# A change to a kernel

A Trainium2 kernel in Tile for eight cores. Each change is traced through the code before it is run; then its result is given, and at the end why.

## The inputs

From the reference program:

~~~python
kernel_name = 'mk_seq_preln_d1_jaxref_r8_93ebb0'
_drawn_inputs = setup_float32
def setup_float32(seed: int=0):
    np.random.seed(seed)
    _w = jnp.asarray
    def _L0_attn_setup():
        import jax, jax.numpy as jnp
        import numpy as np
        from jax import lax
        N_EMBD = 128
        N_HEAD = 16
        HEAD_DIM = N_EMBD // N_HEAD
        EPS = 1e-06
        B, T = (4, 256)
        def _feature_map(x):
            return jax.nn.elu(x) + 1.0
        key = jax.random.key(0)
        ks = jax.random.split(key, 5)
        scale = 1.0 / np.sqrt(N_EMBD)
        return {'x': jax.random.normal(ks[0], (B, T, N_EMBD), jnp.float32), 'W_attn': jax.random.normal(ks[1], (N_EMBD, 3 * N_EMBD), jnp.float32) * scale, 'b_attn': jax.random.normal(ks[2], (3 * N_EMBD,), jnp.float32) * 0.01, 'W_proj': jax.random.normal(ks[3], (N_EMBD, N_EMBD), jnp.float32) * scale, 'b_proj': jax.random.normal(ks[4], (N_EMBD,), jnp.float32) * 0.01}
    _L0_attn_in = _L0_attn_setup()
    def _L0_ffn_setup():
        import jax, jax.numpy as jnp
        import numpy as np
        B, S, D = (4, 256, 128)
        EXP = 4
        H = EXP * D
        E = 8
        TOP_K = 2
        key = jax.random.key(0)
        ks = jax.random.split(key, 8)
        scale1 = 1.0 / np.sqrt(D)
        scale2 = 1.0 / np.sqrt(H)
        x = jax.random.normal(ks[0], (B, S, D), dtype=jnp.float32)
        W1 = jax.random.uniform(ks[1], (E, D, H), jnp.float32, -scale1, scale1)
        b1 = jax.random.uniform(ks[2], (E, H), jnp.float32, -scale1, scale1)
        W2 = jax.random.uniform(ks[3], (E, H, D), jnp.float32, -scale2, scale2)
        b2 = jax.random.uniform(ks[4], (E, D), jnp.float32, -scale2, scale2)
        Wr = jax.random.uniform(ks[5], (D, E), jnp.float32, -scale1, scale1)
        br = jax.random.uniform(ks[6], (E,), jnp.float32, -scale1, scale1)
        return {'input_emb': x, 'W1': W1, 'b1': b1, 'W2': W2, 'b2': b2, 'Wr': Wr, 'br': br}
    _L0_ffn_in = _L0_ffn_setup()
    _d = {'L0_attn_x': _L0_attn_in['x'], 'L0_attn_W_attn': _L0_attn_in['W_attn'], 'L0_attn_b_attn': _L0_attn_in['b_attn'], 'L0_attn_W_proj': _L0_attn_in['W_proj'], 'L0_attn_b_proj': _L0_attn_in['b_proj'], 'L0_ffn_W1': _L0_ffn_in['W1'], 'L0_ffn_b1': _L0_ffn_in['b1'], 'L0_ffn_W2': _L0_ffn_in['W2'], 'L0_ffn_b2': _L0_ffn_in['b2'], 'L0_ffn_Wr': _L0_ffn_in['Wr'], 'L0_ffn_br': _L0_ffn_in['br']}
    _x0 = _d['L0_attn_x']
    _d['L0_attn_x'] = jax.random.normal(jax.random.fold_in(jax.random.key(0), 1), (16, 256, 128), dtype=_x0.dtype)
    del _x0
    return _d
def setup_float32(seed=0):
    import zlib
    import numpy as np
    out = dict(_drawn_inputs(seed))
    spreads = {}
    factors = {'L0_attn_b_attn': 3.594, 'L0_attn_b_proj': 3.761, 'L0_ffn_b1': 3.826, 'L0_ffn_b2': 3.225}
    for name, (base, spread) in spreads.items():
        noise = np.random.default_rng([zlib.crc32(name.encode()), seed]).standard_normal(out[name].shape)
        drawn = base * np.exp(spread * noise) if base else spread * noise
        out[name] = jnp.asarray(drawn.astype(out[name].dtype))
    for name, factor in factors.items():
        out[name] = (out[name] * factor).astype(out[name].dtype)
    return out
def setup_inputs():
    return {k: jnp.asarray(v).astype(jnp.bfloat16) for k, v in setup_float32(0).items()}
~~~

## The kernel

This version passes the check below.

~~~python
import ml_dtypes
import numpy as np
from concourse import bass, mybir
from concourse.libnrt import (
    CoreAddress,
    get_dma_mask_from_physical,
    logical_to_physical_core_id,
)
BF = mybir.dt.bfloat16
F32 = mybir.dt.float32
ACT = mybir.ActivationFunctionType
ALU = mybir.AluOpType
AX = mybir.AxisListType
RANKS = ("core_a", "core_b", "hbm")
C_ID, C_TRI, C_BLK, C_ONE, C_M64, C_RM = 0, 128, 256, 384, 512, 576
C_END = 580
def input_shard_spec():
    return {"L0_attn_x": (RANKS, None, None)}
def _consts():
    c = np.zeros((128, C_END), np.float32)
    p = np.arange(128)
    c[:, C_ID:C_ID + 128] = np.eye(128)
    c[:, C_TRI:C_TRI + 128] = p[:, None] <= p[None, :]
    c[:, C_BLK:C_BLK + 128] = (p[:, None] // 8) == (p[None, :] // 8)
    c[:, C_ONE:C_ONE + 128] = 1.0
    c[:, C_M64:C_M64 + 64] = (p[:, None] % 64) <= np.arange(64)[None, :]
    c[:, C_RM:C_RM + 4] = ((p[:, None] % 32) // 8) == np.arange(4)[None, :]
    return c.astype(ml_dtypes.bfloat16)
def kernel(tc, ins, outs):
    nc = tc.nc
    out = outs[0]
    x = ins["L0_attn_x"]
    PE, V, S, G = nc.tensor, nc.vector, nc.scalar, nc.gpsimd
    with (
        tc.tile_pool(name="w", bufs=1) as wp,
        tc.tile_pool(name="act", bufs=2) as ap,
        tc.tile_pool(name="hp", bufs=4) as hp,
        tc.tile_pool(name="psg", bufs=3, space=bass.MemoryType.PSUM) as psg,
        tc.tile_pool(name="pss", bufs=2, space=bass.MemoryType.PSUM) as pss,
        tc.tile_pool(name="psy", bufs=3, space=bass.MemoryType.PSUM) as psy,
    ):
        xs = [wp.tile([128, 2, 128], BF, name=f"xs{b}") for b in range(2)]
        cst = wp.tile([128, C_END], BF, name="cst")
        wat = wp.tile([128, 384], BF, name="wat")
        wpr = wp.tile([128, 128], BF, name="wpr")
        wr = wp.tile([128, 8], BF, name="wr")
        w1 = [wp.tile([128, 512], BF, name=f"w1_{e}") for e in range(8)]
        w2 = [wp.tile([128, 4, 128], BF, name=f"w2_{e}") for e in range(8)]
        brow = wp.tile([2, 384], BF, name="brow")
        bprow = wp.tile([1, 128], BF, name="bprow")
        brr = wp.tile([1, 8], BF, name="brr")
        b1r = wp.tile([32, 128], BF, name="b1r")
        b2r = wp.tile([8, 128], BF, name="b2r")
        b1t = wp.tile([128, 32], F32, name="b1t")
        eps5 = wp.tile([128, 1], F32, name="eps5")
        eps6 = wp.tile([128, 1], F32, name="eps6")
        neg1 = wp.tile([128, 1], F32, name="neg1")
        one2 = wp.tile([2, 256], BF, name="one2")
        every = wp.tile([128, 8, 4, 128], BF, name="every")
        res = [wp.tile([128, 2, 128], BF, name=f"res{b}") for b in range(2)]
        table = nc.inline_tensor(_consts(), name="own_consts")
        V.memset(eps5[:], 1e-5)
        V.memset(eps6[:], 1e-6)
        V.memset(neg1[:], -1.0)
        V.memset(one2[:], 1.0)
        V.memset(brow[:], 1.0)
        warm = ap.tile([128, 1], F32, name="warm")
        S.activation(warm[:], eps5[:], ACT.Ln, bias=eps5[:])
        for b in range(2):
            nc.sync.dma_start(out=xs[b][:], in_=x[b].rearrange("(n p) d -> p n d", p=128))
        nc.scalar.dma_start(out=cst[:], in_=table[:])
        nc.scalar.dma_start(out=wat[:], in_=ins["L0_attn_W_attn"][:, :])
        nc.gpsimd.dma_start(out=brow[0:1, :], in_=ins["L0_attn_b_attn"].rearrange("(o n) -> o n", o=1))
        nc.gpsimd.dma_start(out=bprow[:], in_=ins["L0_attn_b_proj"].rearrange("(o n) -> o n", o=1))
        nc.sync.dma_start(out=wpr[:], in_=ins["L0_attn_W_proj"][:, :])
        nc.gpsimd.dma_start(out=wr[:], in_=ins["L0_ffn_Wr"][:, :])
        nc.gpsimd.dma_start(out=brr[:], in_=ins["L0_ffn_br"].rearrange("(o n) -> o n", o=1))
        nc.gpsimd.dma_start(out=b1r[:], in_=ins["L0_ffn_b1"].rearrange("e (c p) -> (e c) p", p=128))
        nc.gpsimd.dma_start(out=b2r[:], in_=ins["L0_ffn_b2"][:, :])
        for e in range(8):
            nc.sync.dma_start(out=w1[e][:], in_=ins["L0_ffn_W1"][e])
            nc.sync.dma_start(out=w2[e][:], in_=ins["L0_ffn_W2"][e].rearrange("(c p) d -> p c d", p=128))
        G.memset(every[:], 0.0)
        ident = cst[:, C_ID:C_ID + 128]
        tri = cst[:, C_TRI:C_TRI + 128]
        blk = cst[:, C_BLK:C_BLK + 128]
        ones = cst[:, C_ONE:C_ONE + 128]
        m64 = cst[:, C_M64:C_M64 + 64]
        def layernorm(src, dst, b, tag):
            st = ap.tile([128, 2, 6], F32, name=f"st{tag}")
            mv = ap.tile([128, 2, 2], F32, name=f"mv{tag}")
            ln = ap.tile([128, 2], F32, name=f"ln{tag}")
            rs = ap.tile([128, 2], F32, name=f"rs{tag}")
            for n in range(2):
                V.bn_stats(out=st[:, n, :], in_=src[:, n, :])
                V.bn_aggr(out=mv[:, n, :], in_=st[:, n, :])
            S.activation(ln[:], mv[:, :, 1], ACT.Ln, bias=eps5[:])
            S.activation(rs[:], ln[:], ACT.Exp, scale=-0.5)
            for n in range(2):
                V.tensor_scalar(dst[:, n, :], src[:, n, :], mv[:, n, 0:1], rs[:, n:n + 1], ALU.subtract, ALU.mult)
        def transpose2(src, dst):
            tp = psg.tile([128, 256], BF, name="tp", tag="g")
            for n in range(2):
                PE.transpose(tp[:, n * 128:(n + 1) * 128], src[:, n, :], ident)
            S.activation(dst[:], tp[:], ACT.Copy)
        b1p = psg.tile([128, 32], BF, name="b1p", tag="g")
        PE.transpose(b1p[:], b1r[:], cst[0:32, C_ID:C_ID + 32])
        V.tensor_copy(b1t[:], b1p[:])
        state = {}
        def attention(b):
            xn = ap.tile([128, 2, 128], BF, name="xn")
            layernorm(xs[b], xn, b, "a")
            xt = ap.tile([128, 256], BF, name="xt")
            transpose2(xn, xt)
            def feature(ps, dst, shape, name):
                ex = ap.tile(shape, F32, name=name)
                S.activation(ex[:], ps, ACT.Exp, bias=neg1[:])
                V.scalar_tensor_tensor(dst, ex[:], 1.0, ps, ALU.min, ALU.max)
            qk = psg.tile([128, 512], F32, name="qk", tag="g")
            for j in range(2):
                o = qk[:, j * 256:(j + 1) * 256]
                PE.matmul(o, brow[:, j * 128:(j + 1) * 128], one2[:], start=True, stop=False)
                PE.matmul(o, wat[:, j * 128:(j + 1) * 128], xt[:], start=False, stop=True)
            qkf = ap.tile([128, 512], BF, name="qkf")
            feature(qk[:], qkf[:], [128, 512], "qke")
            qf, kf = qkf[:, 0:256], qkf[:, 256:512]
            kv = psg.tile([128, 2, 256], F32, name="kv", tag="g")
            for n in range(2):
                PE.matmul(kv[:, n, :], one2[:, 0:128], brow[:, 128:384], start=True, stop=False)
                PE.matmul(kv[:, n, :], xt[:, n * 128:(n + 1) * 128], wat[:, 128:384], start=False, stop=True)
            kt = ap.tile([128, 2, 128], BF, name="kt")
            feature(kv[:, :, 0:128], kt[:], [128, 2, 128], "kte")
            vt = ap.tile([128, 2, 128], BF, name="vt")
            vm = ap.tile([128, 2, 4, 128], BF, name="vm")
            G.memset(vm[:], 0.0)
            V.tensor_scalar(vt[:], kv[:, :, 128:256], 1.0, None, ALU.subtract)
            for n in range(2):
                src = kv[:, n, 128:256].rearrange("p (g r j) -> p r g j", g=4, r=4)
                for r in range(4):
                    dst = vm[:, n, r, :].rearrange("p (g r j) -> p r g j", g=4, r=4)
                    G.tensor_copy(dst[:, r], vt[:, n, :].rearrange("p (g r j) -> p r g j", g=4, r=4)[:, r])
            qm = ap.tile([128, 4, 256], BF, name="qm")
            for r in range(4):
                V.tensor_scalar(qm[:, r, :], qf, cst[:, C_RM + r:C_RM + r + 1], None, ALU.mult)
            sc = ap.tile([128, 4, 2, 4, 64], BF, name="sc")
            for g in range(4):
                ps = pss.tile([128, 512], F32, name="ps", tag="s")
                for n in range(2):
                    for c in range(2):
                        t0 = n * 128 + c * 64
                        PE.matmul(
                            ps[64 * c:64 * c + 64, n * 256:(n + 1) * 256],
                            kf[32 * g:32 * g + 32, t0:t0 + 64],
                            qm[32 * g:32 * g + 32, :, t0:t0 + 64],
                            start=True, stop=True, skip_group_check=True,
                            tile_position=(32 * g, 64 * c),
                        )
                V.tensor_tensor(
                    sc[:, g].rearrange("p n r t -> p (n r) t"),
                    ps[:].rearrange("p (a t) -> p a t", t=64),
                    m64.unsqueeze(1).broadcast_to([128, 8, 64]),
                    ALU.mult,
                )
            cd = psg.tile([128, 512], F32, name="cd", tag="g")
            cum, den = cd[:, 0:256], cd[:, 256:512]
            PE.matmul(cum[:, 0:128], kt[:, 0, :], tri, start=True, stop=True)
            PE.matmul(cum[:, 128:256], kt[:, 0, :], ones, start=True, stop=False)
            PE.matmul(cum[:, 128:256], kt[:, 1, :], tri, start=False, stop=True)
            qc = ap.tile([128, 256], BF, name="qc")
            V.tensor_tensor(qc[:], cum, qf, ALU.mult)
            PE.matmul(den, blk, qc[:], start=True, stop=True)
            dl = ap.tile([128, 256], F32, name="dl")
            rd = ap.tile([128, 256], F32, name="rd")
            S.activation(dl[:], den, ACT.Ln, bias=eps6[:])
            S.activation(rd[:], dl[:], ACT.Exp, scale=-1.0)
            sp = psg.tile([128, 3, 128], F32, name="sp", tag="g")
            PE.matmul(sp[:, 0, :], kt[0:64, 0, :], vt[0:64, 0, :], start=True, stop=True)
            PE.matmul(sp[:, 1, :], kt[:, 0, :], vt[:, 0, :], start=True, stop=True)
            PE.matmul(sp[:, 2, :], kt[:, 0, :], vt[:, 0, :], start=True, stop=False)
            PE.matmul(sp[:, 2, :], kt[0:64, 1, :], vt[0:64, 1, :], start=False, stop=True)
            stt = ap.tile([128, 3, 128], BF, name="stt")
            V.tensor_tensor(stt[:], sp[:], blk.unsqueeze(1).broadcast_to([128, 3, 128]), ALU.mult)
            yn = ap.tile([128, 256], BF, name="yn")
            ynv = yn[:].rearrange("p (n c t) -> p c n t", n=2, c=2)
            rdv = rd[:].rearrange("p (n c t) -> p c n t", n=2, c=2)
            for c in range(2):
                yp = psy.tile([128, 2, 64], F32, name="yp", tag="y")
                for n in range(2):
                    ch = 2 * n + c
                    if ch:
                        PE.matmul(yp[:, n, :], stt[:, ch - 1, :], qf[:, ch * 64:ch * 64 + 64],
                                  start=(n == (0 if c else 1)), stop=False, skip_group_check=True)
                for n in range(2):
                    ch = 2 * n + c
                    for g in range(4):
                        for r in range(4):
                            PE.matmul(
                                yp[32 * g:32 * g + 32, n, :],
                                vm[64 * c:64 * c + 64, n, r, 32 * g:32 * g + 32],
                                sc[64 * c:64 * c + 64, g, n, r, :],
                                start=False, stop=(r == 3), skip_group_check=True,
                                tile_position=(64 * c, 32 * g),
                            )
                V.tensor_tensor(ynv[:, c], yp[:], rdv[:, c], ALU.mult)
            xp = psg.tile([128, 2, 128], F32, name="xp", tag="g")
            for n in range(2):
                PE.matmul(xp[:, n, :], one2[0:1, 0:128], bprow[:], start=True, stop=False)
                PE.matmul(xp[:, n, :], ident, xs[b][:, n, :], start=False, stop=False)
                PE.matmul(xp[:, n, :], yn[:, n * 128:(n + 1) * 128], wpr[:], start=False, stop=True)
            x1 = ap.tile([128, 2, 128], F32, name="x1")
            V.tensor_copy(x1[:], xp[:])
            xn2 = ap.tile([128, 2, 128], BF, name="xn2")
            layernorm(x1, xn2, b, "b")
            xt2 = ap.tile([128, 256], BF, name="xt2")
            transpose2(xn2, xt2)
            lg = psg.tile([128, 2, 8], F32, name="lg", tag="g")
            for n in range(2):
                PE.matmul(lg[:, n, :], one2[0:1, 0:128], brr[:], start=True, stop=False)
                PE.matmul(lg[:, n, :], xt2[:, n * 128:(n + 1) * 128], wr[:], start=False, stop=True)
            m8 = ap.tile([128, 2, 8], F32, name="m8")
            df = ap.tile([128, 2, 8], F32, name="df")
            mk = ap.tile([128, 2, 8], F32, name="mk")
            r8 = ap.tile([128, 2, 8], F32, name="r8")
            rb = ap.tile([128, 2, 8], BF, name="rb")
            sm = ap.tile([128, 2], F32, name="sm")
            for n in range(2):
                V.max(m8[:, n, :], lg[:, n, :])
            V.tensor_tensor(df[:], lg[:], m8[:, :, 0:1].broadcast_to([128, 2, 8]), ALU.subtract)
            V.tensor_tensor(mk[:], lg[:], m8[:, :, 1:2].broadcast_to([128, 2, 8]), ALU.is_ge)
            S.activation(df[:], df[:], ACT.Exp)
            V.tensor_tensor(mk[:], mk[:], df[:], ALU.mult)
            V.tensor_reduce(sm[:], mk[:], AX.X, ALU.add)
            V.reciprocal(sm[:], sm[:])
            V.tensor_tensor(r8[:], mk[:], sm[:].unsqueeze(2).broadcast_to([128, 2, 8]), ALU.mult)
            V.tensor_copy(rb[:], r8[:])
            rtp = psg.tile([8, 256], BF, name="rtp", tag="g")
            for n in range(2):
                PE.transpose(rtp[:, n * 128:(n + 1) * 128], rb[:, n, :], ident)
            rt = ap.tile([8, 256], BF, name="rt")
            V.tensor_copy(rt[:], rtp[:])
            bp = psg.tile([128, 2, 128], F32, name="bp", tag="g")
            for n in range(2):
                PE.matmul(bp[:, n, :], rt[:, n * 128:(n + 1) * 128], b2r[:], start=True, stop=True)
            acc = ap.tile([128, 2, 128], F32, name="acc")
            V.tensor_tensor(acc[:], bp[:], x1[:], ALU.add)
            state[b] = (xt2, r8, acc)
        def moe(b):
            xt2, r8, acc = state[b]
            for e in range(8):
                ht = hp.tile([128, 4, 256], BF, name="ht")
                for c2 in range(2):
                    hps = psg.tile([128, 2, 256], F32, name="hps", tag="g")
                    for k in range(2):
                        c = 2 * c2 + k
                        PE.matmul(hps[:, k, :], w1[e][:, c * 128:(c + 1) * 128], xt2[:], start=True, stop=True)
                        bias = b1t[:, e * 4 + c:e * 4 + c + 1]
                        if c == 3:
                            V.tensor_scalar(ht[:, c, :], hps[:, k, :], bias, 0.0, ALU.add, ALU.max)
                        else:
                            S.activation(ht[:, c, :], hps[:, k, :], ACT.Relu, bias=bias)
                yo = psy.tile([128, 2, 128], F32, name="yo", tag="y")
                for n in range(2):
                    for c in range(4):
                        PE.matmul(yo[:, n, :], ht[:, c, n * 128:(n + 1) * 128], w2[e][:, c, :],
                                  start=(c == 0), stop=(c == 3))
                    dst = res[b] if e == 7 else acc
                    V.scalar_tensor_tensor(dst[:, n, :], yo[:, n, :], r8[:, n, e:e + 1], acc[:, n, :],
                                           ALU.mult, ALU.add)
        def send(b, cc, recv):
            for arm in tc.SwitchCoreId([mybir.EngineType.Pool], n=128):
                r = arm.logical % 8
                if r == 0:
                    cc.wait_entry_barrier(synchronizes=[])
                    cc.wait_inc(recv, 4 * 8 + 3 * 16, acquire=[every[:, :, 2 * b:2 * b + 2, :]])
                else:
                    dst = logical_to_physical_core_id(arm.logical - r, arm.node_id_4)
                    to = CoreAddress.from_physical(dst)
                    cc.remote_dma(
                        every[:, r, 2 * b:2 * b + 2, :], res[b][:], remote_sem=recv,
                        pid=to.pnc, routing_id=to.rid,
                        dma_engine_mask=get_dma_mask_from_physical(arm.pa.phys, dst),
                    )
        outv = out.rearrange("(r b) (n p) d -> b p r n d", r=8, p=128)
        attention(0)
        attention(1)
        with tc.collective(replica_groups=[list(range(8))], shared_outs=[every[:]], sems=2) as cc:
            for b in range(2):
                moe(b)
                send(b, cc, cc.sems[b])
                nc.sync.dma_start(out=outv[b, :, 0], in_=res[b][:])
                for r in range(1, 8):
                    eng = nc.sync if r % 2 else nc.scalar
                    eng.dma_start(out=outv[b, :, r], in_=every[:, r, 2 * b:2 * b + 2, :])
~~~

## The check

Each version is built for the chip and then run in the instruction-level simulator with its race detector on. The run must end, and the outputs must be finite and agree with the reference within bounds. A version can fail by a data race, a semaphore race, a deadlock, NaN or inf, wrong values, a read of memory that it has not written, or a refusal by the build. The simulator fills memory that was never written with NaN and refuses most reads of bytes that still belong to an earlier tile. Tile gives a tile its slot at its first write; tiles of one tag take their slots in the order in which the code first writes them, while other ready work may be reordered; a deadlock over slots is found when the kernel is built.

## Change 1, to the kernel above

~~~diff
--- before.py
+++ after.py
@@ -12,18 +12,20 @@
 ALU = mybir.AluOpType
 AX = mybir.AxisListType
 RANKS = ("core_a", "core_b", "hbm")
-C_ID, C_TRI, C_BLK, C_ONE, C_M64, C_RM = 0, 128, 256, 384, 512, 576
-C_END = 580
+C_ID, C_TRI, C_BLK, C_ONE, C_M64, C_NEG, C_RM = 0, 128, 256, 384, 512, 576, 640
+C_END = 644
 def input_shard_spec():
     return {"L0_attn_x": (RANKS, None, None)}
 def _consts():
     c = np.zeros((128, C_END), np.float32)
     p = np.arange(128)
+    t64 = np.arange(64)
     c[:, C_ID:C_ID + 128] = np.eye(128)
     c[:, C_TRI:C_TRI + 128] = p[:, None] <= p[None, :]
     c[:, C_BLK:C_BLK + 128] = (p[:, None] // 8) == (p[None, :] // 8)
     c[:, C_ONE:C_ONE + 128] = 1.0
-    c[:, C_M64:C_M64 + 64] = (p[:, None] % 64) <= np.arange(64)[None, :]
+    c[:, C_M64:C_M64 + 64] = (p[:, None] % 64) <= t64[None, :]
+    c[:, C_NEG:C_NEG + 64] = np.where((p[:, None] % 64) <= t64[None, :], 0.0, -1e38)
     c[:, C_RM:C_RM + 4] = ((p[:, None] % 32) // 8) == np.arange(4)[None, :]
     return c.astype(ml_dtypes.bfloat16)
 def kernel(tc, ins, outs):
@@ -36,57 +38,80 @@
         tc.tile_pool(name="act", bufs=2) as ap,
         tc.tile_pool(name="hp", bufs=4) as hp,
         tc.tile_pool(name="psg", bufs=3, space=bass.MemoryType.PSUM) as psg,
-        tc.tile_pool(name="pss", bufs=2, space=bass.MemoryType.PSUM) as pss,
-        tc.tile_pool(name="psy", bufs=3, space=bass.MemoryType.PSUM) as psy,
+        tc.tile_pool(name="psh", bufs=3, space=bass.MemoryType.PSUM) as psh,
+        tc.tile_pool(name="psy", bufs=2, space=bass.MemoryType.PSUM) as psy,
     ):
+        S.preload_act_table_set("natural_log_exp_and_others")
         xs = [wp.tile([128, 2, 128], BF, name=f"xs{b}") for b in range(2)]
         cst = wp.tile([128, C_END], BF, name="cst")
         wat = wp.tile([128, 384], BF, name="wat")
         wpr = wp.tile([128, 128], BF, name="wpr")
+        wr0 = wp.tile([128, 8], BF, name="wr0")
+        wrb = wp.tile([128, 8], BF, name="wrb")
         wr = wp.tile([128, 8], BF, name="wr")
-        w1 = [wp.tile([128, 512], BF, name=f"w1_{e}") for e in range(8)]
-        w2 = [wp.tile([128, 4, 128], BF, name=f"w2_{e}") for e in range(8)]
+        w1r = [wp.tile([128, 4, 512], BF, name=f"w1r{h}") for h in range(2)]
+        w1b = [wp.tile([128, 4, 512], BF, name=f"w1b{h}") for h in range(2)]
+        w1 = [wp.tile([128, 4, 128], BF, name=f"w1_{e}") for e in range(8)]
+        w2 = [wp.tile([128, 4, 4, 128], BF, name=f"w2_{h}") for h in range(2)]
         brow = wp.tile([2, 384], BF, name="brow")
         bprow = wp.tile([1, 128], BF, name="bprow")
-        brr = wp.tile([1, 8], BF, name="brr")
-        b1r = wp.tile([32, 128], BF, name="b1r")
         b2r = wp.tile([8, 128], BF, name="b2r")
-        b1t = wp.tile([128, 32], F32, name="b1t")
         eps5 = wp.tile([128, 1], F32, name="eps5")
         eps6 = wp.tile([128, 1], F32, name="eps6")
         neg1 = wp.tile([128, 1], F32, name="neg1")
         one2 = wp.tile([2, 256], BF, name="one2")
+        xn2s = [wp.tile([128, 2, 128], BF, name=f"xn2_{b}") for b in range(2)]
+        vms = [wp.tile([128, 2, 4, 128], BF, name=f"vm{b}") for b in range(2)]
         every = wp.tile([128, 8, 4, 128], BF, name="every")
         res = [wp.tile([128, 2, 128], BF, name=f"res{b}") for b in range(2)]
         table = nc.inline_tensor(_consts(), name="own_consts")
+        W1, W2 = ins["L0_ffn_W1"], ins["L0_ffn_W2"]
+        V.memset(brow[:], 1.0)
         V.memset(eps5[:], 1e-5)
         V.memset(eps6[:], 1e-6)
         V.memset(neg1[:], -1.0)
         V.memset(one2[:], 1.0)
-        V.memset(brow[:], 1.0)
-        warm = ap.tile([128, 1], F32, name="warm")
-        S.activation(warm[:], eps5[:], ACT.Ln, bias=eps5[:])
+        for h in range(2):
+            V.memset(w1b[h][96:128], 0.0)
+        V.memset(wrb[:], 0.0)
+        def row(ap1, n):
+            return ap1.rearrange("(o n) -> o n", o=1)
         for b in range(2):
-            nc.sync.dma_start(out=xs[b][:], in_=x[b].rearrange("(n p) d -> p n d", p=128))
+            nc.sync.dma_start(out=xs[b][:], in_=x[b].rearrange("(p n) d -> p n d", n=2))
         nc.scalar.dma_start(out=cst[:], in_=table[:])
         nc.scalar.dma_start(out=wat[:], in_=ins["L0_attn_W_attn"][:, :])
-        nc.gpsimd.dma_start(out=brow[0:1, :], in_=ins["L0_attn_b_attn"].rearrange("(o n) -> o n", o=1))
-        nc.gpsimd.dma_start(out=bprow[:], in_=ins["L0_attn_b_proj"].rearrange("(o n) -> o n", o=1))
+        nc.scalar.dma_start(out=brow[0:1, :], in_=row(ins["L0_attn_b_attn"], 384))
+        nc.scalar.dma_start(out=bprow[:], in_=row(ins["L0_attn_b_proj"], 128))
         nc.sync.dma_start(out=wpr[:], in_=ins["L0_attn_W_proj"][:, :])
-        nc.gpsimd.dma_start(out=wr[:], in_=ins["L0_ffn_Wr"][:, :])
-        nc.gpsimd.dma_start(out=brr[:], in_=ins["L0_ffn_br"].rearrange("(o n) -> o n", o=1))
-        nc.gpsimd.dma_start(out=b1r[:], in_=ins["L0_ffn_b1"].rearrange("e (c p) -> (e c) p", p=128))
+        for h in range(2):
+            es = slice(4 * h, 4 * h + 4)
+            nc.sync.dma_start(out=w1r[h][0:127], in_=W1[es, 0:127].rearrange("e p f -> p e f"))
+            nc.sync.dma_start(out=w1b[h][0:127], in_=W1[es, 127:128].rearrange("e p f -> p e f").broadcast_to([127, 4, 512]))
+            if h == 0:
+                nc.sync.dma_start(out=w1r[0][127:128], in_=ins["L0_ffn_b1"][0:4].rearrange("(o e) f -> o e f", o=1))
+                nc.sync.dma_start(out=w1r[1][127:128], in_=ins["L0_ffn_b1"][4:8].rearrange("(o e) f -> o e f", o=1))
+            nc.sync.dma_start(out=w2[h][:].rearrange("p e c d -> p e (c d)"),
+                              in_=W2[es].rearrange("e (p c) d -> p e (c d)", c=4))
+        nc.gpsimd.dma_start(out=wr0[0:127], in_=ins["L0_ffn_Wr"][0:127, :])
+        nc.gpsimd.dma_start(out=wr0[127:128], in_=row(ins["L0_ffn_br"], 8))
+        nc.gpsimd.dma_start(out=wrb[0:127], in_=ins["L0_ffn_Wr"][127:128, :].broadcast_to([127, 8]))
         nc.gpsimd.dma_start(out=b2r[:], in_=ins["L0_ffn_b2"][:, :])
-        for e in range(8):
-            nc.sync.dma_start(out=w1[e][:], in_=ins["L0_ffn_W1"][e])
-            nc.sync.dma_start(out=w2[e][:], in_=ins["L0_ffn_W2"][e].rearrange("(c p) d -> p c d", p=128))
-        G.memset(every[:], 0.0)
+        for b in range(2):
+            G.memset(vms[b][:], 0.0)
+            G.memset(xn2s[b][:, :, 127:128], 1.0)
+        G.tensor_tensor(wr[:], wr0[:], wrb[:], ALU.subtract)
+        V.memset(every[:], 0.0)
+        def fix_w1(e):
+            h, k = divmod(e, 4)
+            v = "p (q c) -> p c q"
+            G.tensor_tensor(w1[e][:], w1r[h][:, k].rearrange(v, c=4), w1b[h][:, k].rearrange(v, c=4), ALU.subtract)
         ident = cst[:, C_ID:C_ID + 128]
         tri = cst[:, C_TRI:C_TRI + 128]
         blk = cst[:, C_BLK:C_BLK + 128]
         ones = cst[:, C_ONE:C_ONE + 128]
         m64 = cst[:, C_M64:C_M64 + 64]
-        def layernorm(src, dst, b, tag):
+        neg = cst[:, C_NEG:C_NEG + 64]
+        def layernorm(src, dst, tag, w):
             st = ap.tile([128, 2, 6], F32, name=f"st{tag}")
             mv = ap.tile([128, 2, 2], F32, name=f"mv{tag}")
             ln = ap.tile([128, 2], F32, name=f"ln{tag}")
@@ -94,57 +119,63 @@
             for n in range(2):
                 V.bn_stats(out=st[:, n, :], in_=src[:, n, :])
                 V.bn_aggr(out=mv[:, n, :], in_=st[:, n, :])
+            yield
             S.activation(ln[:], mv[:, :, 1], ACT.Ln, bias=eps5[:])
             S.activation(rs[:], ln[:], ACT.Exp, scale=-0.5)
-            for n in range(2):
-                V.tensor_scalar(dst[:, n, :], src[:, n, :], mv[:, n, 0:1], rs[:, n:n + 1], ALU.subtract, ALU.mult)
-        def transpose2(src, dst):
-            tp = psg.tile([128, 256], BF, name="tp", tag="g")
-            for n in range(2):
-                PE.transpose(tp[:, n * 128:(n + 1) * 128], src[:, n, :], ident)
-            S.activation(dst[:], tp[:], ACT.Copy)
-        b1p = psg.tile([128, 32], BF, name="b1p", tag="g")
-        PE.transpose(b1p[:], b1r[:], cst[0:32, C_ID:C_ID + 32])
-        V.tensor_copy(b1t[:], b1p[:])
+            yield
+            for n in range(2):
+                V.tensor_scalar(dst[:, n, 0:w], src[:, n, 0:w], mv[:, n, 0:1], rs[:, n:n + 1], ALU.subtract, ALU.mult)
+            yield
         state = {}
         def attention(b):
             xn = ap.tile([128, 2, 128], BF, name="xn")
-            layernorm(xs[b], xn, b, "a")
+            yield from layernorm(xs[b], xn, "a", 128)
             xt = ap.tile([128, 256], BF, name="xt")
-            transpose2(xn, xt)
-            def feature(ps, dst, shape, name):
-                ex = ap.tile(shape, F32, name=name)
-                S.activation(ex[:], ps, ACT.Exp, bias=neg1[:])
-                V.scalar_tensor_tensor(dst, ex[:], 1.0, ps, ALU.min, ALU.max)
+            tp = psg.tile([128, 256], BF, name="tp", tag="g")
+            for n in range(2):
+                PE.transpose(tp[:, n * 128:(n + 1) * 128], xn[:, n, :], ident)
+            S.activation(xt[:].rearrange("d (p n) -> d n p", n=2), tp[:].rearrange("d (n p) -> d n p", n=2), ACT.Copy)
+            yield
             qk = psg.tile([128, 512], F32, name="qk", tag="g")
             for j in range(2):
                 o = qk[:, j * 256:(j + 1) * 256]
                 PE.matmul(o, brow[:, j * 128:(j + 1) * 128], one2[:], start=True, stop=False)
                 PE.matmul(o, wat[:, j * 128:(j + 1) * 128], xt[:], start=False, stop=True)
+            qke = ap.tile([128, 512], F32, name="qke")
+            S.activation(qke[:], qk[:], ACT.Exp, bias=neg1[:])
+            yield
+            vp = psg.tile([128, 2, 128], F32, name="vp", tag="g")
+            for n in range(2):
+                PE.matmul(vp[:, n, :], one2[0:1, 0:128], brow[0:1, 256:384], start=True, stop=False)
+                PE.matmul(vp[:, n, :], xt[:, n * 128:(n + 1) * 128], wat[:, 256:384], start=False, stop=True)
+            vt = ap.tile([128, 2, 128], BF, name="vt")
+            vm = vms[b]
+            S.activation(vt[:], vp[:], ACT.Copy)
+            for r in range(4):
+                v = "p n (g r j) -> p r n g j"
+                vs = vt[:].rearrange(v, g=4, r=4)[:, r]
+                vd = vm[:, :, r, :].rearrange(v, g=4, r=4)[:, r]
+                G.tensor_copy(vd, vs)
             qkf = ap.tile([128, 512], BF, name="qkf")
-            feature(qk[:], qkf[:], [128, 512], "qke")
             qf, kf = qkf[:, 0:256], qkf[:, 256:512]
-            kv = psg.tile([128, 2, 256], F32, name="kv", tag="g")
-            for n in range(2):
-                PE.matmul(kv[:, n, :], one2[:, 0:128], brow[:, 128:384], start=True, stop=False)
-                PE.matmul(kv[:, n, :], xt[:, n * 128:(n + 1) * 128], wat[:, 128:384], start=False, stop=True)
+            V.scalar_tensor_tensor(qkf[:], qke[:], 1.0, qk[:], ALU.min, ALU.max)
+            yield
+            ktp = psg.tile([128, 2, 128], BF, name="ktp", tag="g")
+            for n in range(2):
+                PE.transpose(ktp[:, n, :], kf[:, n * 128:(n + 1) * 128], ident)
             kt = ap.tile([128, 2, 128], BF, name="kt")
-            feature(kv[:, :, 0:128], kt[:], [128, 2, 128], "kte")
-            vt = ap.tile([128, 2, 128], BF, name="vt")
-            vm = ap.tile([128, 2, 4, 128], BF, name="vm")
-            G.memset(vm[:], 0.0)
-            V.tensor_scalar(vt[:], kv[:, :, 128:256], 1.0, None, ALU.subtract)
-            for n in range(2):
-                src = kv[:, n, 128:256].rearrange("p (g r j) -> p r g j", g=4, r=4)
-                for r in range(4):
-                    dst = vm[:, n, r, :].rearrange("p (g r j) -> p r g j", g=4, r=4)
-                    G.tensor_copy(dst[:, r], vt[:, n, :].rearrange("p (g r j) -> p r g j", g=4, r=4)[:, r])
+            S.activation(kt[:], ktp[:], ACT.Copy)
             qm = ap.tile([128, 4, 256], BF, name="qm")
             for r in range(4):
                 V.tensor_scalar(qm[:, r, :], qf, cst[:, C_RM + r:C_RM + r + 1], None, ALU.mult)
+            yield
             sc = ap.tile([128, 4, 2, 4, 64], BF, name="sc")
-            for g in range(4):
-                ps = pss.tile([128, 512], F32, name="ps", tag="s")
+            def scores(g):
+                ps = psh.tile([128, 512], F32, name="ps", tag="h")
+                on_act = g % 2 == 0
+                if on_act:
+                    PE.matmul(ps[:], ident, neg.unsqueeze(1).broadcast_to([128, 8, 64]),
+                              start=True, stop=False, skip_group_check=True)
                 for n in range(2):
                     for c in range(2):
                         t0 = n * 128 + c * 64
@@ -152,15 +183,21 @@
                             ps[64 * c:64 * c + 64, n * 256:(n + 1) * 256],
                             kf[32 * g:32 * g + 32, t0:t0 + 64],
                             qm[32 * g:32 * g + 32, :, t0:t0 + 64],
-                            start=True, stop=True, skip_group_check=True,
+                            start=not on_act, stop=True, skip_group_check=True,
                             tile_position=(32 * g, 64 * c),
                         )
-                V.tensor_tensor(
-                    sc[:, g].rearrange("p n r t -> p (n r) t"),
-                    ps[:].rearrange("p (a t) -> p a t", t=64),
-                    m64.unsqueeze(1).broadcast_to([128, 8, 64]),
-                    ALU.mult,
-                )
+                if on_act:
+                    S.activation(sc[:, g].rearrange("p n r t -> p (n r t)"), ps[:], ACT.Relu)
+                else:
+                    V.tensor_tensor(
+                        sc[:, g].rearrange("p n r t -> p (n r) t"),
+                        ps[:].rearrange("p (a t) -> p a t", t=64),
+                        m64.unsqueeze(1).broadcast_to([128, 8, 64]),
+                        ALU.mult,
+                    )
+            scores(0)
+            scores(1)
+            yield
             cd = psg.tile([128, 512], F32, name="cd", tag="g")
             cum, den = cd[:, 0:256], cd[:, 256:512]
             PE.matmul(cum[:, 0:128], kt[:, 0, :], tri, start=True, stop=True)
@@ -168,11 +205,17 @@
             PE.matmul(cum[:, 128:256], kt[:, 1, :], tri, start=False, stop=True)
             qc = ap.tile([128, 256], BF, name="qc")
             V.tensor_tensor(qc[:], cum, qf, ALU.mult)
+            yield
+            scores(2)
+            yield
+            scores(3)
+            yield
             PE.matmul(den, blk, qc[:], start=True, stop=True)
             dl = ap.tile([128, 256], F32, name="dl")
             rd = ap.tile([128, 256], F32, name="rd")
             S.activation(dl[:], den, ACT.Ln, bias=eps6[:])
             S.activation(rd[:], dl[:], ACT.Exp, scale=-1.0)
+            yield
             sp = psg.tile([128, 3, 128], F32, name="sp", tag="g")
             PE.matmul(sp[:, 0, :], kt[0:64, 0, :], vt[0:64, 0, :], start=True, stop=True)
             PE.matmul(sp[:, 1, :], kt[:, 0, :], vt[:, 0, :], start=True, stop=True)
@@ -180,47 +223,57 @@
             PE.matmul(sp[:, 2, :], kt[0:64, 1, :], vt[0:64, 1, :], start=False, stop=True)
             stt = ap.tile([128, 3, 128], BF, name="stt")
             V.tensor_tensor(stt[:], sp[:], blk.unsqueeze(1).broadcast_to([128, 3, 128]), ALU.mult)
+            yield
             yn = ap.tile([128, 256], BF, name="yn")
             ynv = yn[:].rearrange("p (n c t) -> p c n t", n=2, c=2)
             rdv = rd[:].rearrange("p (n c t) -> p c n t", n=2, c=2)
+            yps = [psy.tile([128, 2, 64], F32, name="yp", tag="y") for c in range(2)]
             for c in range(2):
-                yp = psy.tile([128, 2, 64], F32, name="yp", tag="y")
                 for n in range(2):
                     ch = 2 * n + c
                     if ch:
-                        PE.matmul(yp[:, n, :], stt[:, ch - 1, :], qf[:, ch * 64:ch * 64 + 64],
+                        PE.matmul(yps[c][:, n, :], stt[:, ch - 1, :], qf[:, ch * 64:ch * 64 + 64],
                                   start=(n == (0 if c else 1)), stop=False, skip_group_check=True)
-                for n in range(2):
-                    ch = 2 * n + c
+            for n in range(2):
+                for r in range(4):
                     for g in range(4):
-                        for r in range(4):
+                        for c in range(2):
                             PE.matmul(
-                                yp[32 * g:32 * g + 32, n, :],
+                                yps[c][32 * g:32 * g + 32, n, :],
                                 vm[64 * c:64 * c + 64, n, r, 32 * g:32 * g + 32],
                                 sc[64 * c:64 * c + 64, g, n, r, :],
                                 start=False, stop=(r == 3), skip_group_check=True,
                                 tile_position=(64 * c, 32 * g),
                             )
-                V.tensor_tensor(ynv[:, c], yp[:], rdv[:, c], ALU.mult)
+            for c in range(2):
+                V.tensor_tensor(ynv[:, c], yps[c][:], rdv[:, c], ALU.mult)
+            yield
             xp = psg.tile([128, 2, 128], F32, name="xp", tag="g")
+            ynn = yn[:].rearrange("k (p n) -> k n p", n=2)
             for n in range(2):
                 PE.matmul(xp[:, n, :], one2[0:1, 0:128], bprow[:], start=True, stop=False)
                 PE.matmul(xp[:, n, :], ident, xs[b][:, n, :], start=False, stop=False)
-                PE.matmul(xp[:, n, :], yn[:, n * 128:(n + 1) * 128], wpr[:], start=False, stop=True)
-            x1 = ap.tile([128, 2, 128], F32, name="x1")
-            V.tensor_copy(x1[:], xp[:])
-            xn2 = ap.tile([128, 2, 128], BF, name="xn2")
-            layernorm(x1, xn2, b, "b")
+                PE.matmul(xp[:, n, :], ynn[:, n, :], wpr[:], start=False, stop=True)
+            yield
+            xn2 = xn2s[b]
+            yield from layernorm(xp, xn2, "b", 127)
             xt2 = ap.tile([128, 256], BF, name="xt2")
-            transpose2(xn2, xt2)
+            tp = psg.tile([128, 256], BF, name="tp", tag="g")
+            for n in range(2):
+                PE.transpose(tp[:, n * 128:(n + 1) * 128], xn2[:, n, :], ident)
+            S.activation(xt2[:], tp[:], ACT.Copy)
+            r8 = ap.tile([128, 2, 8], F32, name="r8")
+            acc = ap.tile([128, 2, 128], F32, name="acc")
+            state[b] = (xt2, r8, acc, xp)
+            yield
+        def router(b):
+            xt2, r8, acc, xp = state[b]
             lg = psg.tile([128, 2, 8], F32, name="lg", tag="g")
             for n in range(2):
-                PE.matmul(lg[:, n, :], one2[0:1, 0:128], brr[:], start=True, stop=False)
-                PE.matmul(lg[:, n, :], xt2[:, n * 128:(n + 1) * 128], wr[:], start=False, stop=True)
+                PE.matmul(lg[:, n, :], xt2[:, n * 128:(n + 1) * 128], wr[:], start=True, stop=True)
             m8 = ap.tile([128, 2, 8], F32, name="m8")
             df = ap.tile([128, 2, 8], F32, name="df")
             mk = ap.tile([128, 2, 8], F32, name="mk")
-            r8 = ap.tile([128, 2, 8], F32, name="r8")
             rb = ap.tile([128, 2, 8], BF, name="rb")
             sm = ap.tile([128, 2], F32, name="sm")
             for n in range(2):
@@ -228,44 +281,54 @@
             V.tensor_tensor(df[:], lg[:], m8[:, :, 0:1].broadcast_to([128, 2, 8]), ALU.subtract)
             V.tensor_tensor(mk[:], lg[:], m8[:, :, 1:2].broadcast_to([128, 2, 8]), ALU.is_ge)
             S.activation(df[:], df[:], ACT.Exp)
+            yield
             V.tensor_tensor(mk[:], mk[:], df[:], ALU.mult)
             V.tensor_reduce(sm[:], mk[:], AX.X, ALU.add)
             V.reciprocal(sm[:], sm[:])
             V.tensor_tensor(r8[:], mk[:], sm[:].unsqueeze(2).broadcast_to([128, 2, 8]), ALU.mult)
             V.tensor_copy(rb[:], r8[:])
+            yield
             rtp = psg.tile([8, 256], BF, name="rtp", tag="g")
             for n in range(2):
                 PE.transpose(rtp[:, n * 128:(n + 1) * 128], rb[:, n, :], ident)
             rt = ap.tile([8, 256], BF, name="rt")
             V.tensor_copy(rt[:], rtp[:])
-            bp = psg.tile([128, 2, 128], F32, name="bp", tag="g")
-            for n in range(2):
-                PE.matmul(bp[:, n, :], rt[:, n * 128:(n + 1) * 128], b2r[:], start=True, stop=True)
-            acc = ap.tile([128, 2, 128], F32, name="acc")
-            V.tensor_tensor(acc[:], bp[:], x1[:], ALU.add)
-            state[b] = (xt2, r8, acc)
+            yield
+            for n in range(2):
+                PE.matmul(xp[:, n, :], rt[:, n * 128:(n + 1) * 128], b2r[:], start=False, stop=True, skip_group_check=True)
+            S.activation(acc[:], xp[:], ACT.Copy)
+            yield
         def moe(b):
-            xt2, r8, acc = state[b]
-            for e in range(8):
+            xt2, r8, acc, xp = state[b]
+            def up(e):
                 ht = hp.tile([128, 4, 256], BF, name="ht")
                 for c2 in range(2):
-                    hps = psg.tile([128, 2, 256], F32, name="hps", tag="g")
+                    hps = psh.tile([128, 2, 256], F32, name="hps", tag="h")
                     for k in range(2):
-                        c = 2 * c2 + k
-                        PE.matmul(hps[:, k, :], w1[e][:, c * 128:(c + 1) * 128], xt2[:], start=True, stop=True)
-                        bias = b1t[:, e * 4 + c:e * 4 + c + 1]
-                        if c == 3:
-                            V.tensor_scalar(ht[:, c, :], hps[:, k, :], bias, 0.0, ALU.add, ALU.max)
-                        else:
-                            S.activation(ht[:, c, :], hps[:, k, :], ACT.Relu, bias=bias)
+                        PE.matmul(hps[:, k, :], w1[e][:, 2 * c2 + k, :], xt2[:], start=True, stop=True)
+                    dst = ht[:, 2 * c2:2 * c2 + 2, :]
+                    if (2 * e + c2) % 6 == 5:
+                        V.tensor_scalar(dst, hps[:], 0.0, None, ALU.max)
+                    else:
+                        S.activation(dst, hps[:], ACT.Relu)
+                return ht
+            def down(e, ht):
                 yo = psy.tile([128, 2, 128], F32, name="yo", tag="y")
                 for n in range(2):
                     for c in range(4):
-                        PE.matmul(yo[:, n, :], ht[:, c, n * 128:(n + 1) * 128], w2[e][:, c, :],
+                        PE.matmul(yo[:, n, :], ht[:, c, n * 128:(n + 1) * 128], w2[e // 4][:, e % 4, c, :],
                                   start=(c == 0), stop=(c == 3))
                     dst = res[b] if e == 7 else acc
                     V.scalar_tensor_tensor(dst[:, n, :], yo[:, n, :], r8[:, n, e:e + 1], acc[:, n, :],
                                            ALU.mult, ALU.add)
+            ht = up(0)
+            yield
+            for e in range(8):
+                nxt = up(e + 1) if e < 7 else None
+                yield
+                down(e, ht)
+                ht = nxt
+                yield
         def send(b, cc, recv):
             for arm in tc.SwitchCoreId([mybir.EngineType.Pool], n=128):
                 r = arm.logical % 8
@@ -280,14 +343,41 @@
                         pid=to.pnc, routing_id=to.rid,
                         dma_engine_mask=get_dma_mask_from_physical(arm.pa.phys, dst),
                     )
-        outv = out.rearrange("(r b) (n p) d -> b p r n d", r=8, p=128)
-        attention(0)
-        attention(1)
+        outv = out.rearrange("(r b) (p n) d -> b p r n d", r=8, n=2)
+        def store(b):
+            nc.sync.dma_start(out=outv[b, :, 0], in_=res[b][:])
+            for r in range(1, 8):
+                nc.sync.dma_start(out=outv[b, :, r], in_=every[:, r, 2 * b:2 * b + 2, :])
+        def step(gen, k=1):
+            for _ in range(k):
+                if next(gen, gen) is gen:
+                    return False
+            return True
+        def weave(main, side, k=1):
+            alive = True
+            while step(main):
+                if alive:
+                    alive = step(side, k)
+            while alive:
+                alive = step(side, k)
+        LAG = 3
+        a0, a1 = attention(0), attention(1)
+        step(a0, LAG)
+        for e in range(8):
+            fix_w1(e)
+        while step(a0):
+            step(a1)
         with tc.collective(replica_groups=[list(range(8))], shared_outs=[every[:]], sems=2) as cc:
-            for b in range(2):
-                moe(b)
-                send(b, cc, cc.sems[b])
-                nc.sync.dma_start(out=outv[b, :, 0], in_=res[b][:])
-                for r in range(1, 8):
-                    eng = nc.sync if r % 2 else nc.scalar
-                    eng.dma_start(out=outv[b, :, r], in_=every[:, r, 2 * b:2 * b + 2, :])
+            m0 = moe(0)
+            step(m0)
+            rt0 = router(0)
+            weave(rt0, a1)
+            weave(m0, a1)
+            send(0, cc, cc.sems[0])
+            store(0)
+            m1 = moe(1)
+            step(m1)
+            weave(router(1), m1)
+            weave(m1, m1)
+            send(1, cc, cc.sems[1])
+            store(1)
~~~

### Trace

1. Hunks in order.
- Constants: adds `C_NEG` (64 columns of 0 / -1e38), and `C_RM` moves to 640.
- Pools: PSUM becomes psg 3, psh 3 (tag "h", shared by scores and `hps`), psy 2.
- Tiles: new `wr0`, `wrb`, `w1r`, `w1b`, merged `w2`, per-batch `xn2s` and `vms`. `b1t`, `b1r`, `brr` are dropped.
- Loads: tokens are split as "(p n)". W1's last row is broadcast and replaced by b1.
- Attention: becomes a generator. `kt` comes from a transpose, V from `vp`, and even-g scores are masked by a matmul plus Relu.
- `yps`: both tiles are allocated together and the loops are reordered.
- `x1` is dropped: `xp` stays in PSUM and receives the b2 term later.
- Router and moe become generators driven by `weave`. `acc` is created in attention and written in the router.

2. PSUM banks: 3+3+2 = 8, each tile at most 2 KiB (`ps` is 512 fp32, exactly one bank). This fits. The new SBUF weights take 4 KiB per partition each for two `w1r`, two `w1b` and two `w2`, and 1 KiB for each of eight `w1`: 32 KiB, far below the limit.

3. Token order. `xt[:].rearrange("d (p n) -> d n p", n=2)` writes column 2p+n from `tp` block n, which holds tokens 2p+n, so `xt` is in natural order. `ynn` reads yn[:, 2p+n] back for block n, matching `xs` and `outv`. Order is kept.

4. Features. `brow` row 1 is ones and `one2` has two rows, so qk = q+1; exp with bias -1 gives exp(q), and min/max yields elu+1. `vp` uses row 0 only, so V carries no +1. `vms` is zeroed by `G.memset` before the four strided copies. `kt` comes from a bf16 transpose of `kf` into bf16 PSUM. All are written before being read.

5. Scores. For g=0 the ident matmul starts the whole bank with 0 or -1e38, setting bits on all quadrants and 512 columns; the four tiled matmuls use start=False and add. Does Relu equal the mask? Features are nonnegative, so kept entries pass and masked ones become 0; -1e38 is finite in bf16. Odd g uses start=True without accumulating, then the multiply by `m64`. Equivalent.

6. `yps`. For c=0, `start` is on n=1 (ch 2), clearing the bank; then n=0, r=0 overwrites and r=1..3 add. For c=1, n=0 starts, and n=1 finds clear bits and overwrites. The c=0 and c=1 row tiles target different banks, so interleaving c puts no two row tiles in one bank.

7. W1 fold. Normalised rows sum to zero, so value 127 is minus the sum of the others; hence `w1r - w1b` for rows 0..126. Row 127 holds b1 minus 0, since `w1b[h][96:128]` is zeroed and the DMA covers only 0..126. `xn2s` column 127 is 1.0 and layernorm writes only 0:127. Hidden unit h = 4q+c matches W2's "(p c)". `wr` is built likewise. Sound up to rounding.

8. Slots of tag "g". Attention has 19 yields: tp at 4, qk 5, vp 6, ktp 7, cd 9 (closed at 12), sp 13, xp 15, tp 19. With lag 3, a0(9) opens cd0 while qk1 is open, then a1(6) opens vp1: three open. At a0(19), xp0, xp1 and tp0 are open: three. When a0 ends, a1 is at 16, so xp1 is already held; lg0, rtp0 and tp1 pass through the third slot in turn, each read before the next is written. No cycle appears.

9. Does `xp` hold its bits for the late add? The writes are n=0 with `start=True`, two adds, then n=1 with `start=True` in the same bank (1 KiB in all). The Trainium skill's PSUM page says `first_mm` clears bits over the whole 2 KiB bank on the written quadrants. So n=1's start clears the bits of columns 0..127; data stays, so layernorm reads correctly. Later `PE.matmul(xp[:, n, :], rt..., start=False, ...)` with n=0 finds clear bits and overwrites: acc[:, 0] becomes the b2 term alone, without the residual. For n=1 it adds. Half the tokens lose x1: finite, wrong values.

10. Generators for batch 0: `step(m0)` runs up(0); `weave(rt0, a1)` exhausts the router, writing r8 and acc, before `weave(m0, a1)` calls down(0). The order is good there.

11. Batch 1: `step(m1)` runs up(0), then `weave(router(1), m1)` alternates.
- Router trip 1: lg, df, exp. m1: up(1), yield.
- Router trip 2: r8, rb. m1: `down(0, ht)`.
- Router trip 3: rtp, rt. m1: up(2).
- Router trip 4: the b2 matmul and `S.activation(acc[:], xp[:], ACT.Copy)`. m1: down(1).

Is acc(1) written before down(0)? down(0) issues `V.scalar_tensor_tensor(dst[:, n, :], yo[:, n, :], r8[:, n, e:e + 1], acc[:, n, :], ...)` with dst = acc, e=0. r8 exists from trip 2. The only earlier writer of acc could be the Copy, which comes in trip 4, after down(0) in program order. Tile derives dependencies from code order, so the Copy becomes a later write and cannot precede this read.

12. What bytes does it read? `acc` is in `ap` with bufs=2 and is created once per batch, so acc(1) takes a slot of its own, not yet written by any acc. The first access is this instruction, reading what it is about to write first. That is a read of unwritten memory. The Copy in trip 4 later overwrites the result, so any NaN may not survive, and expert 0's share is lost as well.

13. Sends and stores: `send(0)` and `store(0)` come after all of m0's downs, and `send(1)` after `weave(m1, m1)` drains m1. `every` is cleared by V instead of G, before the collective that shares it. The semaphore counts are unchanged.

14. Ranking. Two faults are certain on every schedule: acc(1) read before its first write (step 11), and the cleared bits on `xp` half 0 (step 9). The bit fault shows only when finished outputs are compared; the unwritten read stops the run before that. The forecast is a read of never-written memory, with wrong values behind it.

Verdict before the run: it reads memory that it has not written, or goes out of bounds (chance of passing: 3 in 100).

### Result

The version read memory that it had not written, or went out of bounds.

~~~text
concourse.bass_interp.WorkerFailure: Worker process crashed during simulation: 1 (exit code 1), 2 (exit code 1), 3 (exit code 1), 4 (exit code 1), 5 (exit code 1), 6 (exit code 1), 7 (exit code 1), 8 (exit code 1)
Worker 1 raised RuntimeError: Attempt to read data for sbuf tensor acc_606 (id: 96) accessed memory that's uninitialized
(The other workers' errors are in this exception's `raised`, and on stderr.)
~~~

## Trying a fix

Step 11 found it: the message's `acc_606` is the `acc` that `down(0)` reads before `router(1)` copies into it; every worker runs this order. Step 9 names the second fault, the cleared bits of `xp`. The patch mends both.

~~~diff
--- before.py
+++ after.py
@@ -252,7 +252,7 @@
             ynn = yn[:].rearrange("k (p n) -> k n p", n=2)
             for n in range(2):
-                PE.matmul(xp[:, n, :], one2[0:1, 0:128], bprow[:], start=True, stop=False)
-                PE.matmul(xp[:, n, :], ident, xs[b][:, n, :], start=False, stop=False)
-                PE.matmul(xp[:, n, :], ynn[:, n, :], wpr[:], start=False, stop=True)
+                PE.matmul(xp[:, n, :], one2[0:1, 0:128], bprow[:], start=(n == 0), stop=False, skip_group_check=True)
+                PE.matmul(xp[:, n, :], ident, xs[b][:, n, :], start=False, stop=False, skip_group_check=True)
+                PE.matmul(xp[:, n, :], ynn[:, n, :], wpr[:], start=False, stop=True, skip_group_check=True)
             yield
             xn2 = xn2s[b]
@@ -378,5 +378,7 @@
             m1 = moe(1)
             step(m1)
-            weave(router(1), m1)
+            rt1 = router(1)
+            step(rt1, 2)
+            weave(rt1, m1)
             weave(m1, m1)
             send(1, cc, cc.sems[1])
~~~

After two router segments, the weave emits rtp with up(1), then the `acc` copy before down(0). One start clears `xp`'s bank; half 1 overwrites on clear bits, and both halves keep their bits for the b2 add. No tile or slot is added. The remaining risks are rounding in the weight fold, which could move a routing choice, and the Vector-side clear of `every`. Both seem smaller than the two faults mended. Chance of passing: 82 in 100.

The patched version passed the check.

The run confirms the two hunks together; the patched version was not run on a chip. They cure the faults: the `acc` copy is now traced before `down(0)`, with no wait added by hand. The pairing of the router's first two steps with `up(1)` and `down(0)` is given up; its last two are still interleaved. The `xp` hunk was not tested alone, so no run shows that it was needed. `weave(m1, m1)` does nothing and could go.

## Why change 1 failed

The deciding rule is code order: a read must follow its producer in the traced program, since Tile takes dependencies from that order. Batch 0 escapes because `weave(rt0, a1)` finishes the router before `weave(m0, a1)` reaches its first `down`. In the first kernel, `attention` wrote `acc` itself. On a chip the failing version's outputs would be wrong (not run): Tile keeps the traced order of the two writes, so the later copy overwrites expert 0's contribution in batch 1.

The second fault rests on the Trainium skill's PSUM page, which says that a start clears the bits of the whole bank and leaves the data. The first kernel was safe because it added nothing to the first half, `xp[:, 0, :]`, after the second half's start.

The trace in hindsight. The forecast was right, and step 11 decided it: its four router trips, with `down(0, ht)` in trip 2 and the copy in trip 4, recount correctly. One remark in step 13 does not hold, without effect on the forecast: `weave(m1, m1)` drains nothing, because the closing `while alive` loop of `weave(router(1), m1)` has already run m1 to its end; `send(1)` still comes after every `down`. The result settles step 12's unwritten slot. Step 9's second fault is not shown by that run, which stopped earlier. It follows from the PSUM rule, and the patched version does not have it: only n = 0 starts there, with `start=(n == 0)`.

To carry over. When generators are interleaved, list each step's reads and writes in the order they will be traced, and check that every consumer's step follows its producer's, separately for each batch whose weaving differs.
